# A change to a kernel

A Trainium2 kernel in Tile. Each change is traced through the code before it is run; then its result is given, and at the end why.

## The inputs

From the reference program:

~~~python
kernel_name = 'mk_cond_seq_d1_seqx_r2_a43de0'
~~~

The reference program's inputs, by name, type and shape:

~~~text
x: float32 [16, 512, 512]
cond_1024: float32 [16, 512]
mask_BxSxSx11_ik0: int32 [16, 512, 512, 11]
L0_cond_W_self: float32 [512, 1024]
L0_cond_b_self: float32 [512]
L0_cond_w_bias: float32 [11]
L0_cond_b_bias: float32 []
L0_cond_Wq: float32 [2, 512, 512]
L0_cond_bq: float32 [2, 512]
L0_cond_Wk: float32 [2, 512, 512]
L0_cond_bk: float32 [2, 512]
L0_cond_Wout: float32 [2, 16, 32, 512]
L0_cond_bout: float32 [2, 512]
~~~

## The kernel

This version passes the check below.

~~~python
from contextlib import ExitStack
import concourse.bass as bass
import concourse.tile as tile
from concourse import mybir
from concourse._compat import with_exitstack
F32 = mybir.dt.float32
I32 = mybir.dt.int32
AF = mybir.ActivationFunctionType
ALU = mybir.AluOpType
AX = mybir.AxisListType
P = 128
NEG = -9000000000000000.0
@with_exitstack
def gat_kernel(
    ctx: ExitStack,
    tc: tile.TileContext,
    xT,
    xn,
    xkvT,
    qT,
    adj,
    wsT,
    b_self,
    b_row,
    w_bias,
    b_bias,
    wq,
    bq,
    wkT,
    bk,
    woT,
    bout,
    out,
):
    nc = tc.nc
    B, F, N = xT.shape
    NG, L = adj.shape[3], adj.shape[4]
    H, DH = 16, 32
    C = F // P
    HL = P // DH
    NT = N // P
    BM = B * NG
    S = 2 * NG
    W = H * S
    R = P // 2
    SCALE = float(1.0 / DH**0.5)
    PSUM = bass.MemoryType.PSUM
    DRAM = bass.MemoryType.DRAM
    const = ctx.enter_context(tc.tile_pool(name="const", bufs=1))
    dram = ctx.enter_context(tc.tile_pool(name="dram", bufs=1, space=DRAM))
    load = ctx.enter_context(tc.tile_pool(name="load", bufs=2))
    sfp = ctx.enter_context(tc.tile_pool(name="sfp", bufs=3))
    msk = ctx.enter_context(tc.tile_pool(name="msk", bufs=2))
    ps_s = ctx.enter_context(tc.tile_pool(name="ps_s", bufs=2, space=PSUM))
    ps_acc = ctx.enter_context(tc.tile_pool(name="ps_acc", bufs=4, space=PSUM))
    ctx.enter_context(tc.manual_schedule())
    ws_v = const.tile([P, C, F], F32, name="ws_v")
    qw = const.tile([P, C, B], F32, name="qw")
    bo = const.tile([P, C], F32, name="bo")
    wb_sb = const.tile([P, L], F32, name="wb_sb")
    bb_sb = const.tile([P, 1], F32, name="bb_sb")
    kvn = const.tile([P, C, BM], F32, name="kvn")
    g0 = const.tile([P, C, W], F32, name="g0")
    zero = const.tile([32, P], F32, name="zero")
    cq_d = dram.tile([B, H, 2, NG], F32, name="cq_d")
    vw_d = dram.tile([2, BM, F], F32, name="vw_d")
    bd_d = dram.tile([B, 32, HL, 2, C, DH], F32, name="bd_d")
    g_d = dram.tile([C * C, P, B - 2, W // C], F32, name="g_d")
    g1_d = dram.tile([C * C, P, W // C], F32, name="g1_d")
    nz_d = dram.tile([B, N], F32, name="nz_d")
    xs, xns, rss, adjs, nzs, sfs, cqs, gs, vds = {}, {}, {}, {}, {}, {}, {}, {}, {}
    adds, fulls, wts, outs, held, sf_ps, conds, prods = {}, {}, {}, [], [None], {}, {}, {}
    def load_x(b):
        xs[b] = load.tile([P, C, N], F32, tag="x", name=f"x{b}", bufs=4)
        nc.sync.dma_start(xs[b], xT[b].rearrange("(c p) n -> p c n", p=P))
    def load_xn(b, h):
        t = xns[b, h] = load.tile([P, 2, F], F32, tag="xn", name=f"xn{b}_{h}")
        nc.sync.dma_start(t, xn[b].rearrange("(p j) f -> p j f", j=4)[:, 2 * h : 2 * h + 2])
    def load_adj(b, h):
        t = adjs[b, h] = load.tile([P, 2, S * L], I32, tag="adj", name=f"adj{b}_{h}", bufs=3)
        nc.sync.dma_start(
            t, adj[b, h * 2 * P : (h + 1) * 2 * P].rearrange("(t p) d m l -> p t (d m l)", p=P)
        )
    def load_cq(b):
        cqs[b] = load.tile([P, H // 2, S], F32, tag="cq", name=f"cq{b}")
        for a in range(2):
            nc.sync.dma_start(
                cqs[b][bass.ts(a, R)].rearrange("p h m -> p (h m)"),
                cq_d[b : b + 1, bass.ts(a, H // 2)].rearrange("b h d m -> b (h d m)").partition_broadcast(R),
            )
    def load_keys(b):
        gs[b] = gp.tile([P, C, W], F32, tag="g", name=f"g{b}")
        src = g1_d if b == 1 else g_d[:, :, b - 2]
        nc.sync.dma_start(gs[b].rearrange("p c (a w) -> p (c a) w", a=C), src.rearrange("x p w -> p x w"))
    def load_values(b):
        vds[b] = gp.tile([P, HL, 2, C, DH], F32, tag="vd", name=f"vd{b}", bufs=1)
        for q in range(4):
            nc.sync.dma_start(vds[b][bass.ts(q, 32)], bd_d[b])
    bb = bd_d.rearrange("b r e i c g -> b r e i (c g)")
    def clear_blocks(zero):
        for e in range(HL):
            for i in range(2):
                j = (e * S) // 32 + i
                lo, hi = max(e * S, 32 * j) - 32 * j, min(e * S + S, 32 * j + 32) - 32 * j
                for a, z in ((0, lo), (hi, 32)):
                    if a < z:
                        nc.sync.dma_start(
                            bb[:, a:z, e, i].rearrange("b r w -> r b w"),
                            zero[: z - a].unsqueeze(1).to_broadcast([z - a, B, P]),
                        )
    def blocks():
        vv = vw_d.rearrange("d (b m) (e w) -> d b m e w", m=NG, e=HL)
        for e in range(HL):
            for i in range(2):
                j = (e * S) // 32 + i
                for d in range(2):
                    lo = max(e * S + d * NG, 32 * j)
                    hi = min(e * S + (d + 1) * NG, 32 * j + 32)
                    if lo < hi:
                        m, r = lo - e * S - d * NG, lo - 32 * j
                        nc.sync.dma_start(bb[:, r : r + hi - lo, e, i], vv[d, :, m : m + hi - lo, e])
    def row_sum(b, j):
        if j == 0:
            rss[b] = msk.tile([P, 4], F32, tag="rs", name=f"rs{b}")
        t = xns[b, j // 2]
        nc.scalar.activation(t[:, j % 2], t[:, j % 2], AF.Identity, accum_out=rss[b][:, j : j + 1])
    def row_mask(b, queue=nc.sync):
        t = msk.tile([P, 4], F32, tag="nz4", name=f"nz4_{b}")
        nc.vector.tensor_scalar(t, rss[b], 0.0, None, ALU.not_equal)
        queue.dma_start(nz_d[b].rearrange("(p j) -> p j", j=4), t)
    def load_nz(b, queue=nc.sync):
        nzs[b] = load.tile([P, N], F32, tag="nz", name=f"nz{b}")
        queue.dma_start(nzs[b], nz_d[b : b + 1].partition_broadcast(P))
    def row_sums(b):
        t = rss[b] = load.tile([P, 2, F], F32, tag="xn", name=f"rx{b}")[:, 0]
        nc.gpsimd.tensor_add(t, xs[b][:, 0], xs[b][:, 1])
        for k in range(2, C):
            nc.gpsimd.tensor_add(t, t, xs[b][:, k])
    def row_flags(b):
        ps = ps_acc.tile([P, 512], F32, tag="acc", name=f"ps_nz{b}")
        nc.tensor.matmul(ps[:, :N], ones, rss[b], start=True, stop=True)
        nzs[b] = load.tile([P, N], F32, tag="nz", name=f"nz{b}")
        nc.vector.tensor_scalar(nzs[b], ps[:, :N], 0.0, None, ALU.not_equal)
    def self_feat(b, f, h, parts=((0, range(C)), (1, range(C)))):
        lo, hi = max(NG, h * N // 2), (h + 1) * N // 2
        for i, ks in parts:
            if (i, ks[0]) == (0, 0):
                if (f, h) == (0, 0):
                    sfs[b] = sfp.tile([P, C, N], F32, tag="sf", name=f"sf{b}")
                    nc.scalar.copy(sfs[b][:, :, :NG], kvn[:, :, bass.ts(b, NG)])
                held[0] = ps_acc.tile([P, 512], F32, tag="acc", name=f"ps_sf{b}_{f}{h}")
            for k in ks:
                for a in range(2):
                    nc.tensor.matmul(
                        held[0][bass.ts(a, R), i * N // 2 : i * N // 2 + hi - lo],
                        ws_v[:, k, bass.ds((2 * f + i) * P + a * R, R)], xs[b][:, k, lo:hi],
                        start=(k == 0), stop=(k == C - 1),
                    )
            if (i, ks[-1]) == (1, C - 1):
                sf_ps[b, f, h] = held[0]
    def self_copy(b, f, h):
        lo, hi = max(NG, h * N // 2), (h + 1) * N // 2
        ps = sf_ps.pop((b, f, h))
        for i in range(2):
            nc.vector.scalar_tensor_tensor(
                sfs[b][:, 2 * f + i, lo:hi], nzs[b][:, lo:hi], qw[:, 2 * f + i, b : b + 1],
                ps[:, i * N // 2 : i * N // 2 + hi - lo], ALU.mult, ALU.add,
            )
    def mask_mul(b, h):
        a = adjs[b, h]
        p = prods[b, h] = msk.tile([P, 2 * S, L], F32, tag="prod", name=f"prod{b}_{h}", bufs=1)
        nc.scalar.copy(p.rearrange("p m l -> p (m l)"), a.rearrange("p t m -> p (t m)"))
        nc.gpsimd.tensor_mul(p, p, wb_sb.unsqueeze(1).to_broadcast([P, 2 * S, L]))
    def mask_count(b, h):
        a = adjs[b, h]
        cond = conds[b, h] = msk.tile([P, 2 * S], F32, tag="cond", name=f"cond{b}_{h}")
        nc.vector.tensor_reduce(cond, a.rearrange("p t (m l) -> p (t m) l", l=L), AX.X, ALU.add)
        nc.vector.tensor_scalar(cond, cond, 0.0, NEG, ALU.is_le, ALU.mult)
    def mask_add(b, h):
        nm = 2 * S
        lb = msk.tile([P, nm], F32, tag="lb", name=f"lb{b}_{h}")
        nc.vector.tensor_reduce(lb, prods.pop((b, h)), AX.X, ALU.add)
        add = msk.tile([P, nm], F32, tag="add", name=f"add{b}_{h}")
        nc.vector.scalar_tensor_tensor(add, conds.pop((b, h)), bb_sb, lb, ALU.add, ALU.add)
        both = adds[b, h] = msk.tile([P, 2, 2, S], F32, tag="both", name=f"both{b}_{h}")
        for a in range(2):
            for g in range(2):
                nc.scalar.copy(
                    both[bass.ts(a, R), :, g], add[bass.ts(g, R)].rearrange("p (t m) -> p t m", t=2)
                )
    def full_add(b, nt):
        f = fulls[b, nt] = msk.tile([P, H * S], F32, tag="full", name=f"full{b}_{nt}").rearrange(
            "p (g h m) -> p g h m", g=2, m=S
        )
        shape = [P, 2, H // 2, S]
        nc.gpsimd.tensor_add(
            f, cqs[b].unsqueeze(1).to_broadcast(shape),
            adds[b, nt // 2][:, nt % 2].unsqueeze(2).to_broadcast(shape),
        )
    def scores(b, nt, g, ps):
        keys = gs[b].rearrange("p c (a w) -> p c a w", a=2)
        for k in range(C):
            for a in range(2):
                nc.tensor.matmul(
                    ps[bass.ts(a, R), g, : W // 2], sfs[b][:, k, bass.ds(nt * P + g * R, R)], keys[:, k, a],
                    start=(k == 0), stop=(k == C - 1),
                )
    full = [P, 2, H, NG]
    def weigh(b, nt, ps):
        pw = ps[:, :, : W // 2]
        p4 = pw.rearrange("p a (h m) -> p a h m", m=NG)
        nc.vector.tensor_add(pw, pw, fulls.pop((b, nt)).rearrange("p g h m -> p g (h m)"))
        mx = soft.tile([P, 2, H], F32, tag="mx", name=f"mx{b}_{nt}")
        nc.vector.tensor_reduce(mx, p4, AX.X, ALU.max)
        s = soft.tile(full, F32, tag="s", name=f"s{b}_{nt}", bufs=3)
        nc.vector.tensor_sub(s, p4, mx.unsqueeze(3).to_broadcast(full))
        return s
    def expo(s):
        sw = s.rearrange("p a h m -> p (a h m)")
        nc.scalar.activation(sw, sw, AF.Exp)
    def weigh_half(b, nt, ps, s, a):
        pw = ps[:, a, : W // 2]
        p3 = pw.rearrange("p (h m) -> p h m", m=NG)
        f = fulls[b, nt].rearrange("p g h m -> p g (h m)")[:, a]
        nc.vector.tensor_add(pw, pw, f)
        mx = soft.tile([P, H], F32, tag="mxh", name=f"mx{b}_{nt}{a}")
        nc.vector.tensor_reduce(mx, p3, AX.X, ALU.max)
        nc.vector.tensor_sub(s[:, a], p3, mx.unsqueeze(2).to_broadcast([P, H, NG]))
        nc.scalar.activation(s[:, a], s[:, a], AF.Exp)
    def turn_half(b, nt, s, a):
        sm = soft.tile([P, H], F32, tag="smh", name=f"sm{b}_{nt}{a}")
        nc.vector.tensor_reduce(sm, s[:, a], AX.X, ALU.add)
        nc.vector.reciprocal(sm, sm)
        nc.vector.tensor_mul(s[:, a], s[:, a], sm.unsqueeze(2).to_broadcast([P, H, NG]))
        nc.vector.transpose(
            wts[b][:, nt, bass.ts(a, W // 2)], s[:, a].rearrange("p h m -> p (h m)")
        )
    def normal(b, nt, s):
        sm = soft.tile([P, 2, H], F32, tag="sm", name=f"sm{b}_{nt}")
        nc.vector.tensor_reduce(sm, s, AX.X, ALU.add)
        nc.vector.reciprocal(sm, sm)
        nc.gpsimd.tensor_mul(s, s, sm.unsqueeze(3).to_broadcast(full))
    def turn(b, nt, s):
        if nt == 0:
            wts[b] = work.tile([P, NT, W], F32, tag="wt", name=f"wt{b}")
        nc.vector.transpose(wts[b][:, nt], s.rearrange("p a h m -> p (a h m)"))
    def attend(b, n, banks, tiles=slice(0, NT)):
        wt = wts[b][:, tiles].rearrange("p t (g w) -> p (t g) w", g=2)
        for i in range(2):
            for e in range(HL):
                j = n * HL * S // 32 + e * S // 32 + i
                for q in range(4):
                    r = bass.ts(q, 32)
                    nc.tensor.matmul(
                        banks[q][bass.ts(e, DH)].rearrange("p (t n) -> p t n", n=32),
                        vds[b][r, e, i, q // 2 * 2 + n], wt[r, :, bass.ts(j, 32)],
                        start=(i == 0), stop=(i == 1),
                    )
    def nodes(t, q):
        return t.rearrange("p c (t q n) -> p (c t) q n", q=2, n=32)[:, :, q]
    def finish(b, o, ns, banks):
        for q in range(4):
            c = bass.ds(q // 2 * 2 + ns[0], len(ns))
            nc.vector.tensor_add(
                nodes(o[:, c], q % 2), banks[q].rearrange("p (a n) -> p a n", n=32),
                nodes(sfs[b][:, c], q % 2),
            )
        for n in ns:
            for k in (n, n + 2):
                nc.scalar.activation(o[:, k], o[:, k], AF.Relu, bias=bo[:, k : k + 1])
    def residual(b, c, o):
        nc.gpsimd.tensor_add(o[:, c], o[:, c], xs[b][:, c])
        outs.append((b, c, o))
    def store():
        for b, c, o in outs:
            nc.sync.dma_start(out[b, bass.ts(c, P)], o[:, c])
        outs.clear()
    with tc.tile_pool(name="setup", bufs=1) as sp:
        wq_sb = sp.tile([P, 2, C, F], F32, name="wq_sb")
        wo_sb = sp.tile([P, 2, C, F], F32, name="wo_sb")
        khT = sp.tile([P, 2 * C, BM], F32, name="khT")
        kvT = sp.tile([P, C, BM], F32, name="kvT")
        q_sb = sp.tile([P, C, B], F32, name="q_sb")
        sel = sp.tile([P, B], F32, name="sel")
        bs_sb = sp.tile([P, C], F32, name="bs_sb")
        bk_sb = sp.tile([P, 2, C], F32, name="bk_sb")
        bq_sb = sp.tile([P, 2, C], F32, name="bq_sb")
        bo_sb = sp.tile([P, 2, C], F32, name="bo_sb")
        bqw = sp.tile([P, 2, C], F32, name="bqw")
        bqbd = sp.tile([P, 2, C, DH], F32, name="bqbd")
        ones = sp.tile([P, P], F32, name="ones")
        br_sb = sp.tile([P, F], F32, name="br_sb")
        ws_q = load.tile([P, C, F], F32, tag="x", name="ws_q", bufs=4)
        wk_sb = [sfp.tile([P, C, F], F32, tag="sf", name=f"wk{d}") for d in range(2)]
        with tc.tile_pool(name="setup_k", bufs=1) as sk:
            xkv = sk.tile([P, C, BM], F32, name="xkv")
            nzk = sk.tile([P, BM], F32, name="nzk")
            rsk = sk.tile([P, BM], F32, name="rsk")
            nc.vector.memset(ones, 1.0)
            ps_q = ps_s.tile([P, 2, 512], F32, tag="s", name="ps_q4")
            nc.vector.memset(ps_q[:, 0], 0.0)
            nc.vector.memset(bqbd, 0.0)
            nc.gpsimd.memset(zero, 0.0)
            nc.gpsimd.memset(sel, 0.0)
            for k in range(C):
                nc.gpsimd.affine_select(
                    out=sel, in_=sel, pattern=[[-1, B]], compare_op=ALU.not_equal, fill=1.0,
                    base=-k * DH, channel_multiplier=1,
                )
            warm = ps_acc.tile([P, 512], F32, tag="acc", name="ps_warm")
            for _ in range(8):
                nc.tensor.matmul(warm[:, :P], ones, ones, start=True, stop=True)
            def rows(sb, src):
                nc.sync.dma_start(sb, src.rearrange("(c p) f -> p c f", p=P))
            def kv_rows(k, n):
                rows(xkv[:, k : k + n], xkvT[k * P : (k + n) * P])
                rows(ws_v[:, k : k + n], wsT[k * P : (k + n) * P])
            kv_rows(0, 1)
            kv_rows(1, 1)
            nc.sync.dma_start(q_sb, qT)
            rows(ws_q, wsT[F:])
            kv_rows(2, 1)
            kv_rows(3, 1)
            nc.sync.dma_start(bs_sb, b_self)
            for d in range(2):
                rows(wk_sb[d], wkT[d])
            nc.sync.dma_start(bk_sb, bk)
            for d in range(2):
                rows(wq_sb[:, d], wq[d])
            nc.sync.dma_start(br_sb, b_row.partition_broadcast(P))
            load_x(0)
            nc.sync.dma_start(wb_sb, w_bias.partition_broadcast(P))
            load_adj(0, 0)
            nc.sync.dma_start(bq_sb, bq)
            nc.sync.dma_start(bb_sb, b_bias.partition_broadcast(P))
            nc.sync.dma_start(bo_sb, bout)
            for d in range(2):
                rows(wo_sb[:, d], woT[d])
            load_x(1)
            load_adj(0, 1)
            nc.gpsimd.tensor_add(rsk, xkv[:, 0], xkv[:, 1])
            for k in range(2, C):
                nc.gpsimd.tensor_add(rsk, rsk, xkv[:, k])
            kv_ps = [ps_acc.tile([P, 512], F32, tag="acc", name=f"ps_kv{fc}") for fc in range(C)]
            def kv_terms(fc, k):
                nc.tensor.matmul(
                    kv_ps[fc][:, :BM], ws_v[:, k, bass.ts(fc, P)], xkv[:, k],
                    start=(k == 0), stop=(k == C - 1),
                )
            for k in range(2):
                for fc in range(C):
                    kv_terms(fc, k)
            for k in range(C):
                nc.tensor.matmul(
                    ps_q[bass.ds(k * DH, B), 0], q_sb[:, k], ws_q[:, k], start=True, stop=True
                )
            q4 = sk.tile([P, F], F32, name="q4")
            nc.scalar.copy(q4, ps_q[:, 0])
            for fc in range(C):
                kv_terms(fc, 2)
            nc.tensor.matmul(ps_q[:, 1, :BM], ones, rsk, start=True, stop=True)
            nc.vector.tensor_scalar(nzk, ps_q[:, 1, :BM], 0.0, None, ALU.not_equal)
            ps = ps_s.tile([P, 2, 512], F32, tag="s", name="ps_q")
            for c in range(C):
                nc.tensor.matmul(
                    ps[:, c % 2, c // 2 * B : (c // 2 + 1) * B], q4[:, bass.ts(c, P)], sel,
                    start=True, stop=True,
                )
            nc.vector.tensor_copy(
                qw.rearrange("p (i a) b -> p a i b", a=2),
                ps[:, :, : 2 * B].rearrange("p a (i b) -> p a i b", b=B),
            )
            for fc in range(C):
                kv_terms(fc, 3)
            for fc in range(C):
                qp = sk.tile([P, B, NG], F32, tag="qp", name=f"qp{fc}", bufs=4)
                engine = nc.gpsimd if fc else nc.vector
                engine.tensor_mul(
                    qp, nzk.rearrange("p (b m) -> p b m", m=NG),
                    qw[:, fc].unsqueeze(2).to_broadcast([P, B, NG]),
                )
                nc.vector.tensor_add(
                    kvn[:, fc], kv_ps[fc][:, :BM], qp.rearrange("p b m -> p (b m)")
                )
                nc.scalar.activation(kvT[:, fc], kvn[:, fc], AF.Identity, bias=bs_sb[:, fc : fc + 1])
            row_sums(0)
            def key_rows(d, jc):
                ps = ps_acc.tile([P, 512], F32, tag="acc", name=f"ps_k{d}{jc}")
                for k in range(C):
                    nc.tensor.matmul(
                        ps[:, :BM], wk_sb[d][:, k, bass.ts(jc, P)], kvT[:, k],
                        start=(k == 0), stop=(k == C - 1),
                    )
                nc.scalar.activation(
                    khT[:, d * C + jc], ps[:, :BM], AF.Identity, bias=bk_sb[:, d, jc : jc + 1],
                )
            def bias_terms(d, c):
                t = msk.tile([P, H * S], F32, tag="full", name=f"bqt{d}{c}")[:, :F]
                nc.vector.scalar_tensor_tensor(
                    t, wq_sb[:, d, c], 1.0, br_sb, ALU.mult, ALU.mult, accum_out=bqw[:, d, c : c + 1],
                )
            def biases():
                nc.vector.tensor_add(bqw, bqw, bq_sb)
                for hl in range(HL):
                    nc.vector.tensor_scalar(
                        bqbd[bass.ts(hl, DH), :, :, hl], bqw[bass.ts(hl, DH)], SCALE, None, ALU.mult
                    )
                nc.vector.tensor_add(bo, bo_sb[:, 0], bo_sb[:, 1])
                nc.vector.tensor_add(bo, bo, bs_sb)
        with tc.tile_pool(name="setup_g", bufs=4) as sg:
            def bias_scores(d):
                ps = ps_acc.tile([P, 512], F32, tag="acc", name=f"ps_c{d}")
                for c in range(C):
                    nc.tensor.matmul(
                        ps[bass.ts(c, DH), :BM], bqbd[:, d, c], khT[:, d * C + c],
                        start=True, stop=True,
                    )
                t = msk.tile([P, H * S], F32, tag="full", name=f"c{d}")[:, :BM]
                nc.scalar.copy(t, ps[:, :BM])
                for c in range(C):
                    nc.gpsimd.dma_start(
                        cq_d[:, bass.ts(c, HL), d].rearrange("b h m -> h b m"),
                        t[c * DH : c * DH + HL].rearrange("p (b m) -> p b m", m=NG),
                    )
            def values(t, ds, k):
                rows = min(P, BM - t * P)
                if k == 0:
                    held[0] = ps_acc.tile([P, 512], F32, tag="acc", name=f"ps_v{t}{ds[0]}")
                ps = held[0]
                for i, d in enumerate(ds):
                    nc.tensor.matmul(
                        ps[bass.ds(i * rows, rows)], kvT[:, k, bass.ds(t * P, rows)], wo_sb[:, d, k],
                        start=(k == 0), stop=(k == C - 1),
                    )
                if k == C - 1:
                    v = msk.tile([P, H * S], F32, tag="full", name=f"v{t}{ds[0]}")[:, :F].rearrange(
                        "p (e c g) -> p e c g", c=C, g=DH
                    )
                    nc.vector.tensor_copy(v, ps.rearrange("p (c e g) -> p e c g", c=C, g=DH))
                    for i, d in enumerate(ds):
                        nc.gpsimd.dma_start(
                            vw_d[d, bass.ds(t * P, rows)],
                            v[bass.ds(i * rows, rows)].rearrange("p e c g -> p (e c g)"),
                        )
            stages = {}
            HB = B // 2
            def keys(runs):
                pairs = [ps_s.tile([P, 2, 512], F32, tag="s", name=f"ps_g{runs[0]}{i}") for i in range(2)]
                at = 0
                for fc, hg, d, lo, hi in runs:
                    n = (hi - lo) * HB * NG
                    for hl in range(HL):
                        r = bass.ts(hl, DH)
                        nc.tensor.matmul(
                            pairs[hl // 2][:, hl % 2, at : at + n], wq_sb[r, d, hg, bass.ts(fc, P)],
                            khT[r, d * C + hg, lo * HB * NG : hi * HB * NG], start=True, stop=True,
                        )
                    at += n
                at = 0
                for fc, hg, d, lo, hi in runs:
                    n = (hi - lo) * HB * NG
                    if (fc, hg) not in stages:
                        stages[fc, hg] = sg.tile([P, B, HL, 2, NG], F32, tag="st", name=f"st{fc}{hg}")
                    st = stages[fc, hg]
                    for half in range(2):
                        to = st[:, lo * HB : hi * HB, bass.ts(half, 2), d].rearrange("p b h m -> p h b m")
                        of = pairs[half][:, :, at : at + n].rearrange("p h (b m) -> p h b m", m=NG)
                        if half == 0:
                            nc.scalar.activation(to, of, AF.Copy, scale=SCALE)
                        else:
                            nc.vector.tensor_scalar(to, of, SCALE, None, ALU.mult)
                    at += n
                    if d == 1 and hi == 2:
                        nc.sync.dma_start(
                            g0[:, fc, bass.ts(hg, W // C)], st[:, 0].rearrange("p h d m -> p (h d m)")
                        )
                        nc.sync.dma_start(g1_d[C * fc + hg], st[:, 1].rearrange("p h d m -> p (h d m)"))
                        nc.sync.dma_start(g_d[C * fc + hg], st[:, 2:])
            def self_step(b, f, h, i, k):
                self_feat(b, f, h, ((i, (k, k + 1)),))
                if (i, k) == (1, C - 2):
                    self_copy(b, f, h)
            other = [(biases, ()), (row_flags, (0,)), (bias_scores, (0,)), (bias_scores, (1,))]
            other += [(self_step, (0, 0, 0, i, k)) for i in range(2) for k in (0, 2)]
            other += [(values, (t, (d,), k)) for t in range(2) for d in range(2) for k in range(C)]
            other += [(values, (2, (0, 1), k)) for k in range(C)] + [(row_flags, (1,))]
            other += [(self_step, (0, 1, 0, i, k)) for i in range(2) for k in (0, 2)]
            halves = [(fc, hg, d, i) for fc in range(C) for hg in range(C) for d in range(2) for i in range(2)]
            bursts = []
            for n in range(0, len(halves), 3):
                runs = []
                for fc, hg, d, i in halves[n : n + 3]:
                    if runs and runs[-1][:3] == (fc, hg, d):
                        runs[-1] = (fc, hg, d, runs[-1][3], i + 1)
                    else:
                        runs.append((fc, hg, d, i, i + 1))
                bursts.append(runs)
            rest = [(d, hg) for hg in range(C) for d in range(2)]
            first = None
            done = 0
            for n, runs in enumerate(bursts):
                for i in range(len(rest)):
                    if i < (3 if n == 0 else 1) or any(fc == 0 and (d, hg) == rest[0] for fc, hg, d, _, _ in runs):
                        key_rows(*rest.pop(0))
                keys(runs)
                if rest:
                    for d in range(2):
                        bias_terms(d, n)
                    continue
                first = n if first is None else first
                while done * (len(bursts) - first) < (n + 1 - first) * len(other):
                    f, args = other[done]
                    f(*args)
                    done += 1
                if n == 6:
                    mask_count(0, 0)
                if n == 7:
                    mask_mul(0, 0)
                if n == 9:
                    mask_add(0, 0)
                    load_cq(0)
                if n == 11:
                    row_sums(1)
                if n == 13:
                    mask_count(0, 1)
                if n == 15:
                    mask_mul(0, 1)
                if n == 18:
                    full_add(0, 0)
    soft = ctx.enter_context(tc.tile_pool(name="soft", bufs=2))
    gp = ctx.enter_context(tc.tile_pool(name="gp", bufs=2))
    work = ctx.enter_context(tc.tile_pool(name="work", bufs=2))
    gs[0] = g0
    with tc.manual_schedule():
        load_keys(1)
        prev = None
        o = None
        banks = None
        for b in range(B):
            def ahead(nt):
                if nt < 2:
                    return ((b, nt, 1),)
                return ((b + 1, 0, 0), (b + 1, 1, 0)) if nt == 3 and b + 1 < B else ()
            for nt in range(NT):
                store()
                if nt == 1:
                    if b + 1 < B:
                        load_adj(b + 1, 0)
                        load_cq(b + 1)
                    if b == 0:
                        clear_blocks(zero)
                        blocks()
                if nt == 2:
                    load_values(b)
                    if b + 1 in rss and b > 0:
                        load_nz(b + 1)
                    if 0 < b < B - 1:
                        load_keys(b + 1)
                    if b + 2 < B:
                        load_x(b + 2)
                    if b + 1 < B:
                        load_adj(b + 1, 1)
                    if b + 2 < B:
                        load_xn(b + 2, 0)
                        load_xn(b + 2, 1)
                if prev is not None:
                    normal(*prev)
                ps = ps_s.tile([P, 2, 512], F32, tag="s", name=f"ps_s{b}_{nt}")
                for part in ahead(nt):
                    self_feat(*part)
                if nt == 2 and b > 0:
                    banks = [ps_acc.tile([P, 512], F32, tag="acc", name=f"ps_o{b - 1}_{q}") for q in range(4)]
                    for n in range(2):
                        attend(b - 1, n, [t[:, bass.ts(n, N // 2)] for t in banks])
                    o = work.tile([P, C, N], F32, tag="o", name=f"o{b - 1}")
                    finish(b - 1, o, (0, 1), banks)
                for g in range(2):
                    scores(b, nt, g, ps)
                if nt == 0 and b > 0:
                    mask_mul(b, 1)
                    mask_count(b, 1)
                if nt == 1:
                    mask_add(b, 1)
                if nt == 2 and b + 1 < B:
                    mask_mul(b + 1, 0)
                    mask_count(b + 1, 0)
                if nt == 3 and b + 1 < B:
                    mask_add(b + 1, 0)
                last = b == B - 1
                for part in ahead(nt):
                    self_copy(*part)
                if last and nt == NT - 1:
                    s = soft.tile(full, F32, tag="s", name=f"s{b}_{nt}", bufs=3)
                    weigh_half(b, nt, ps, s, 0)
                    turn(*prev)
                    weigh_half(b, nt, ps, s, 1)
                else:
                    s = weigh(b, nt, ps)
                    expo(s)
                    if prev is not None:
                        turn(*prev)
                if nt < NT - 1:
                    full_add(b, nt + 1)
                elif b + 1 < B:
                    full_add(b + 1, 0)
                if nt >= 2 and b > 0:
                    residual(b - 1, 2 * nt - 4, o)
                    residual(b - 1, 2 * nt - 3, o)
                if 0 < b < B - 1 and nt < 2:
                    row_sum(b + 1, 2 * nt)
                    row_sum(b + 1, 2 * nt + 1)
                    if nt == 1:
                        row_mask(b + 1)
                prev = (b, nt, s)
        store()
        b = B - 1
        turn_half(*prev, 0)
        turn_half(*prev, 1)
        o = work.tile([P, C, N], F32, tag="o", name=f"o{b}")
        out_b = out[b].rearrange("(c p) n -> p c n", p=P)
        most = [ps_acc.tile([P, 512], F32, tag="acc", name=f"ps_o{b}_{q}") for q in range(4)]
        pairs = [ps_s.tile([P, 2, 512], F32, tag="s", name=f"ps_o{b}_{q}_2") for q in range(2)]
        rest = [pairs[q // 2][:, q % 2] for q in range(4)]
        parts = []
        for lo, hi, banks in ((0, NT - 1, most), (NT - 1, NT, rest)):
            width = (hi - lo) * R
            parts.append((slice(2 * lo, 2 * hi), slice(lo * P, hi * P), width, banks))
            for n in range(2):
                attend(b, n, [t[:, bass.ts(n, width)] for t in banks], slice(lo, hi))
        for ts, ns, width, banks in parts:
            for q in range(4):
                c = bass.ds(q // 2 * 2, 2)
                def of(t):
                    return t[:, c].rearrange("p c (t q n) -> p c t q n", q=2, n=32)[:, :, ts, q % 2]
                nc.vector.tensor_add(
                    of(o), banks[q][:, : 2 * width].rearrange("p (c t n) -> p c t n", c=2, n=32), of(sfs[b])
                )
            for c in range(C):
                nc.scalar.activation(o[:, c, ns], o[:, c, ns], AF.Relu, bias=bo[:, c : c + 1])
        ns = parts[0][1]
        for c in range(3):
            nc.gpsimd.tensor_add(o[:, c, ns], o[:, c, ns], xs[b][:, c, ns])
            nc.sync.dma_start(out_b[:, c, ns], o[:, c, ns])
        ns = parts[1][1]
        nc.vector.tensor_add(o[:, :, ns], o[:, :, ns], xs[b][:, :, ns])
        nc.sync.dma_start(out_b[:, :, ns], o[:, :, ns])
        ns = parts[0][1]
        nc.vector.tensor_add(o[:, 3, ns], o[:, 3, ns], xs[b][:, 3, ns])
        nc.sync.dma_start(out_b[:, 3, ns], o[:, 3, ns])
def kernel(**inputs):
    import numpy as np
    import concourse.bacc as bacc
    from concourse.bass_utils import run_bass_kernel_spmd
    given = {k: np.asarray(v) for k, v in inputs.items()}
    x = given["x"]
    mask = given["mask_BxSxSx11_ik0"]
    w = {k[len("L0_cond_"):]: v for k, v in given.items() if k.startswith("L0_cond_")}
    B, N, F = x.shape
    NG = 20
    def chunked(a):
        return np.moveaxis(a.reshape(*a.shape[:-1], F // P, P), -1, 0)
    host = {
        "xT": x.transpose(0, 2, 1),
        "xn": x,
        "xkvT": x[:, :NG].reshape(B * NG, F).T,
        "qT": chunked(given["cond_1024"]).transpose(0, 2, 1),
        "adj": np.stack([mask[:, :, :NG], mask[:, :NG].transpose(0, 2, 1, 3)], axis=2),
        "wsT": w["W_self"].T,
        "b_self": chunked(w["b_self"]),
        "b_row": w["b_self"].reshape(1, -1),
        "w_bias": w["w_bias"].reshape(1, -1),
        "b_bias": w["b_bias"].reshape(1, 1),
        "wq": w["Wq"],
        "bq": chunked(w["bq"]),
        "wkT": w["Wk"].transpose(0, 2, 1),
        "bk": chunked(w["bk"]),
        "woT": w["Wout"].reshape(2, F, F).transpose(0, 2, 1),
        "bout": chunked(w["bout"]),
    }
    nc = bacc.Bacc("TRN2", target_bir_lowering=False, num_devices=1)
    arrays, args = {}, []
    for name, a in host.items():
        a = np.ascontiguousarray(a)
        arrays[f"in_{name}"] = a
        args.append(nc.dram_tensor(f"in_{name}", a.shape, mybir.dt.from_np(a.dtype), kind="ExternalInput").ap())
    args.append(nc.dram_tensor("out_T", (B, F, N), F32, kind="ExternalOutput").ap())
    with tile.TileContext(nc) as tc:
        gat_kernel(tc, *args)
    r = run_bass_kernel_spmd(nc, [arrays], core_ids=[0])
    return np.ascontiguousarray(np.asarray(r.results[0]["out_T"]).transpose(0, 2, 1))
~~~

## The check

Each version is built for the chip and then run in the instruction-level simulator with its race detector on. The run must end, and the outputs must be finite and agree with the reference within bounds. A version can fail by a data race, a semaphore race, a deadlock, NaN or inf, wrong values, a read of memory that it has not written, or a refusal by the build. The simulator fills memory that was never written with NaN and refuses most reads of bytes that still belong to an earlier tile. Tile gives a tile its slot at its first write; tiles of one tag take their slots in the order in which the code first writes them, while other ready work may be reordered; a deadlock over slots is found when the kernel is built.

## Change 1, to the kernel above

~~~diff
--- before.py
+++ after.py
@@ -197,13 +197,16 @@
             f, cqs[b].unsqueeze(1).to_broadcast(shape),
             adds[b, nt // 2][:, nt % 2].unsqueeze(2).to_broadcast(shape),
         )
-    def scores(b, nt, g, ps):
+    def put_masks(b, nt, g, bank):
+        f = fulls[b, nt].rearrange("p g h m -> p g (h m)")
+        nc.tensor.matmul(bank[:, : W // 2], ident, f[:, g], start=True, stop=False)
+    def scores(b, nt, g, bank, start=True):
         keys = gs[b].rearrange("p c (a w) -> p c a w", a=2)
         for k in range(C):
             for a in range(2):
                 nc.tensor.matmul(
-                    ps[bass.ts(a, R), g, : W // 2], sfs[b][:, k, bass.ds(nt * P + g * R, R)], keys[:, k, a],
-                    start=(k == 0), stop=(k == C - 1),
+                    bank[bass.ts(a, R), : W // 2], sfs[b][:, k, bass.ds(nt * P + g * R, R)], keys[:, k, a],
+                    start=start and k == 0, stop=(k == C - 1),
                 )
     full = [P, 2, H, NG]
     def weigh(b, nt, ps):
@@ -218,11 +221,8 @@
     def expo(s):
         sw = s.rearrange("p a h m -> p (a h m)")
         nc.scalar.activation(sw, sw, AF.Exp)
-    def weigh_half(b, nt, ps, s, a):
-        pw = ps[:, a, : W // 2]
-        p3 = pw.rearrange("p (h m) -> p h m", m=NG)
-        f = fulls[b, nt].rearrange("p g h m -> p g (h m)")[:, a]
-        nc.vector.tensor_add(pw, pw, f)
+    def weigh_half(b, nt, bank, s, a):
+        p3 = bank[:, : W // 2].rearrange("p (h m) -> p h m", m=NG)
         mx = soft.tile([P, H], F32, tag="mxh", name=f"mx{b}_{nt}{a}")
         nc.vector.tensor_reduce(mx, p3, AX.X, ALU.max)
         nc.vector.tensor_sub(s[:, a], p3, mx.unsqueeze(2).to_broadcast([P, H, NG]))
@@ -244,7 +244,7 @@
         if nt == 0:
             wts[b] = work.tile([P, NT, W], F32, tag="wt", name=f"wt{b}")
         nc.vector.transpose(wts[b][:, nt], s.rearrange("p a h m -> p (a h m)"))
-    def attend(b, n, banks, tiles=slice(0, NT)):
+    def attend(b, n, banks, tiles=slice(0, NT), start=True, stop=True):
         wt = wts[b][:, tiles].rearrange("p t (g w) -> p (t g) w", g=2)
         for i in range(2):
             for e in range(HL):
@@ -254,7 +254,7 @@
                     nc.tensor.matmul(
                         banks[q][bass.ts(e, DH)].rearrange("p (t n) -> p t n", n=32),
                         vds[b][r, e, i, q // 2 * 2 + n], wt[r, :, bass.ts(j, 32)],
-                        start=(i == 0), stop=(i == 1),
+                        start=start and i == 0, stop=stop and i == 1,
                     )
     def nodes(t, q):
         return t.rearrange("p c (t q n) -> p (c t) q n", q=2, n=32)[:, :, q]
@@ -530,9 +530,19 @@
     soft = ctx.enter_context(tc.tile_pool(name="soft", bufs=2))
     gp = ctx.enter_context(tc.tile_pool(name="gp", bufs=2))
     work = ctx.enter_context(tc.tile_pool(name="work", bufs=2))
+    ident = ctx.enter_context(tc.tile_pool(name="one", bufs=1)).tile([P, P], F32, name="ident")
     gs[0] = g0
     with tc.manual_schedule():
         load_keys(1)
+        def side(t, lo, hi, q):
+            v = t[:, bass.ds(q // 2 * 2, 2)].rearrange("p c (t q n) -> p c t q n", q=2, n=32)
+            return v[:, :, 2 * lo : 2 * hi, q % 2]
+        def of_bank(bank, lo, hi):
+            return bank[:, : 2 * (hi - lo) * R].rearrange("p (c t n) -> p c t n", c=2, n=32)
+        def put_self(banks, lo, hi, q):
+            nc.tensor.matmul(
+                of_bank(banks[q], lo, hi), ident, side(biased, lo, hi, q), start=True, stop=False
+            )
         prev = None
         o = None
         banks = None
@@ -541,6 +551,12 @@
                 if nt < 2:
                     return ((b, nt, 1),)
                 return ((b + 1, 0, 0), (b + 1, 1, 0)) if nt == 3 and b + 1 < B else ()
+            if b == 1:
+                nc.gpsimd.memset(ident, 0.0)
+                nc.gpsimd.affine_select(
+                    out=ident, in_=ident, pattern=[[-1, P]], compare_op=ALU.not_equal, fill=1.0,
+                    base=0, channel_multiplier=1,
+                )
             for nt in range(NT):
                 store()
                 if nt == 1:
@@ -563,9 +579,16 @@
                     if b + 2 < B:
                         load_xn(b + 2, 0)
                         load_xn(b + 2, 1)
+                if b == B - 1 and nt == 2:
+                    full_add(b, NT - 1)
                 if prev is not None:
                     normal(*prev)
-                ps = ps_s.tile([P, 2, 512], F32, tag="s", name=f"ps_s{b}_{nt}")
+                final = b == B - 1 and nt == NT - 1
+                if final:
+                    ps = [ps_acc.tile([P, 512], F32, tag="acc", name=f"ps_s{b}_{nt}{g}") for g in range(2)]
+                else:
+                    pair = ps_s.tile([P, 2, 512], F32, tag="s", name=f"ps_s{b}_{nt}")
+                    ps = [pair[:, g] for g in range(2)]
                 for part in ahead(nt):
                     self_feat(*part)
                 if nt == 2 and b > 0:
@@ -574,8 +597,16 @@
                         attend(b - 1, n, [t[:, bass.ts(n, N // 2)] for t in banks])
                     o = work.tile([P, C, N], F32, tag="o", name=f"o{b - 1}")
                     finish(b - 1, o, (0, 1), banks)
+                if final:
+                    o_last = gp.tile([P, C, W], F32, tag="g", name=f"o{b}")[:, :, :N]
+                    pair = ps_s.tile([P, 2, 512], F32, tag="s", name=f"ps_o{b}_0")
+                    most = [pair[:, q] for q in range(2)]
+                    most += [ps_acc.tile([P, 512], F32, tag="acc", name=f"ps_o{b}_{q}") for q in (2, 3)]
+                    put_self(most, 0, NT - 1, 0)
                 for g in range(2):
-                    scores(b, nt, g, ps)
+                    if final:
+                        put_masks(b, nt, g, ps[g])
+                    scores(b, nt, g, ps[g], not final)
                 if nt == 0 and b > 0:
                     mask_mul(b, 1)
                     mask_count(b, 1)
@@ -586,21 +617,30 @@
                     mask_count(b + 1, 0)
                 if nt == 3 and b + 1 < B:
                     mask_add(b + 1, 0)
-                last = b == B - 1
                 for part in ahead(nt):
                     self_copy(*part)
-                if last and nt == NT - 1:
+                if b == B - 1 and nt < 2:
+                    if nt == 0:
+                        biased = work.tile([P, C, N], F32, tag="o", name="biased")
+                    for c in (2 * nt, 2 * nt + 1):
+                        nc.scalar.activation(biased[:, c], sfs[b][:, c], AF.Identity, bias=bo[:, c : c + 1])
+                if final:
                     s = soft.tile(full, F32, tag="s", name=f"s{b}_{nt}", bufs=3)
-                    weigh_half(b, nt, ps, s, 0)
+                    weigh_half(b, nt, ps[0], s, 0)
                     turn(*prev)
-                    weigh_half(b, nt, ps, s, 1)
+                    weigh_half(b, nt, ps[1], s, 1)
                 else:
-                    s = weigh(b, nt, ps)
+                    s = weigh(b, nt, pair)
                     expo(s)
                     if prev is not None:
                         turn(*prev)
                 if nt < NT - 1:
-                    full_add(b, nt + 1)
+                    if (b, nt + 1) not in fulls:
+                        full_add(b, nt + 1)
+                    if b == B - 1 and nt < 2:
+                        ns = slice(nt * (N - P), N)
+                        for c in (2 * nt, 2 * nt + 1):
+                            nc.gpsimd.tensor_add(biased[:, c, ns], biased[:, c, ns], xs[b][:, c, ns])
                 elif b + 1 < B:
                     full_add(b + 1, 0)
                 if nt >= 2 and b > 0:
@@ -616,37 +656,36 @@
         b = B - 1
         turn_half(*prev, 0)
         turn_half(*prev, 1)
-        o = work.tile([P, C, N], F32, tag="o", name=f"o{b}")
         out_b = out[b].rearrange("(c p) n -> p c n", p=P)
-        most = [ps_acc.tile([P, 512], F32, tag="acc", name=f"ps_o{b}_{q}") for q in range(4)]
-        pairs = [ps_s.tile([P, 2, 512], F32, tag="s", name=f"ps_o{b}_{q}_2") for q in range(2)]
-        rest = [pairs[q // 2][:, q % 2] for q in range(4)]
-        parts = []
-        for lo, hi, banks in ((0, NT - 1, most), (NT - 1, NT, rest)):
+        pair = ps_s.tile([P, 2, 512], F32, tag="s", name=f"ps_o{b}_0_2")
+        rest = [pair[:, q] for q in range(2)]
+        rest += [ps_acc.tile([P, 512], F32, tag="acc", name=f"ps_o{b}_{q}_2") for q in (2, 3)]
+        for lo, hi, banks, first in ((0, NT - 1, most, 1), (NT - 1, NT, rest, 0)):
+            for q in range(first, 4):
+                put_self(banks, lo, hi, q)
             width = (hi - lo) * R
-            parts.append((slice(2 * lo, 2 * hi), slice(lo * P, hi * P), width, banks))
             for n in range(2):
-                attend(b, n, [t[:, bass.ts(n, width)] for t in banks], slice(lo, hi))
-        for ts, ns, width, banks in parts:
-            for q in range(4):
-                c = bass.ds(q // 2 * 2, 2)
-                def of(t):
-                    return t[:, c].rearrange("p c (t q n) -> p c t q n", q=2, n=32)[:, :, ts, q % 2]
-                nc.vector.tensor_add(
-                    of(o), banks[q][:, : 2 * width].rearrange("p (c t n) -> p c t n", c=2, n=32), of(sfs[b])
-                )
-            for c in range(C):
-                nc.scalar.activation(o[:, c, ns], o[:, c, ns], AF.Relu, bias=bo[:, c : c + 1])
-        ns = parts[0][1]
-        for c in range(3):
-            nc.gpsimd.tensor_add(o[:, c, ns], o[:, c, ns], xs[b][:, c, ns])
-            nc.sync.dma_start(out_b[:, c, ns], o[:, c, ns])
-        ns = parts[1][1]
-        nc.vector.tensor_add(o[:, :, ns], o[:, :, ns], xs[b][:, :, ns])
-        nc.sync.dma_start(out_b[:, :, ns], o[:, :, ns])
-        ns = parts[0][1]
-        nc.vector.tensor_add(o[:, 3, ns], o[:, 3, ns], xs[b][:, 3, ns])
-        nc.sync.dma_start(out_b[:, 3, ns], o[:, 3, ns])
+                attend(b, n, [t[:, bass.ts(n, width)] for t in banks], slice(lo, hi), False, n == 1)
+        def end(lo, hi, banks, q):
+            nc.vector.tensor_max(side(o_last, lo, hi, q), of_bank(banks[q], lo, hi), side(xs[b], lo, hi, q))
+        def send(c, lo, hi):
+            nc.sync.dma_start(out_b[:, c : c + 2, lo * P : hi * P], o_last[:, c : c + 2, lo * P : hi * P])
+        for q in range(2):
+            end(0, NT - 1, most, q)
+        send(0, 0, NT - 1)
+        for q in (2, 3):
+            for n in range(2):
+                nc.scalar.activation(
+                    side(o_last, 0, NT - 1, q)[:, n], of_bank(most[q], 0, NT - 1)[:, n], AF.Relu
+                )
+        for n in (2, 3):
+            ns = slice(0, (NT - 1) * P)
+            nc.gpsimd.tensor_add(o_last[:, n, ns], o_last[:, n, ns], xs[b][:, n, ns])
+        send(2, 0, NT - 1)
+        for q in range(4):
+            end(NT - 1, NT, rest, q)
+            if q % 2:
+                send(q - 1, NT - 1, NT)
 def kernel(**inputs):
     import numpy as np
     import concourse.bacc as bacc
~~~

### Trace

1. Hunks in order.
 - `put_masks` is new: an identity matmul into a score bank. `scores` takes a bank and a start flag.
 - `weigh_half` loses its add of `fulls`. `attend` gains start and stop flags.
 - `ident` [128,128] gets pool "one"; it is filled at b == 1.
 - `side`, `of_bank` and `put_self` are new.
 - At b = B-1: an early `full_add(b, 3)`, the last scores in two "acc" tiles, `o_last` in tag "g", and `most` opened early.
 - `biased` is put in tag "o", written at nt 0 and 1.
 - The tail is rewritten with `tensor_max`, Relu on q 2 and 3, and new stores.

2. Sizes. `values` has t = 2 with two 64-row halves, so BM = 320 and B = 16. S = 40, W = 640, and NT = 4 with N = 512. `ident` adds 512 bytes per partition. The late pools sum to roughly 189,500 bytes against about 212,990, so space is not close. PSUM stays at 2 x 2 + 4 = 8 banks.

3. Is `ident` written before it is read? `memset` and `affine_select` run on GpSimd at b == 1 with value p - i and fill 1.0 where it is zero, which gives the diagonal. The first reads are at b = 15, nt = 3. Its SBUF may overlap the closed setup pools, but it is first written after them, and Tile tracks the releases.

4. Does `put_masks` match the score layout? A score bank g holds partition a*64 + r, columns 320 wide. `fulls` is viewed as p g (h m), so `f[:, g]` is [128, 320], which is what the removed add used. ident.T @ f gives f exactly; 0 times -9e15 is a zero, not NaN. `start=True` clears the bank's bits in all four quadrants and sets columns 0..319. The score matmuls then have `start=start and k == 0` with start False, so they add. A masked entry stays near -9e15 because scores are far below its fp32 spacing of about 1e9. An unmasked entry only changes its summation order.

5. Is `fulls[15, 3]` ready, and does its slot free? The early call at nt = 2 reads `adds[15, 1]`, made by `mask_add(15, 1)` at nt = 1, and `cqs[15]`. Tag "full" has two slots: full15_2 is live, full15_1 was read by `weigh` at nt = 1. So full15_3 takes the latter. The test `(b, nt + 1) not in fulls` then skips a second write at nt = 2. At nt = 0 and 1 the key is absent, so those are still made.

6. `biased`, first trip nt = 0. `self_copy(15, 0, 1)` precedes the activations of chunks 0 and 1; half 0 came at b = 14, nt = 3, and columns 0..19 by the `kvn` copy. All 512 columns are written. Then x is added over slice(0, 512). At nt = 1, chunks 2 and 3 follow `self_copy(15, 1, 1)`, and x is added only over slice(384, 512). So chunks 0 and 1 hold sf+bo+x everywhere, while chunks 2 and 3 hold x only in the last tile.

7. Tag "o", two slots: the order is o12, o13, biased, o14. `biased` takes o12's slot, whose last stores were issued at b = 14, nt = 0. o14 takes o13's slot, with its last stores issued at b = 15, nt = 0, before o14's first write at nt = 2. The old o15 is gone, so nothing evicts `biased`.

8. `o_last` in tag "g", two slots: g1 to g15, then `o_last` as the sixteenth. It takes g14's slot; g14 was last read by the scores of b = 14, nt = 3. First write is `end` in the tail. No cycle.

9. PSUM "s" slots at the end. ps_s15_1 and ps_s15_2 are the occupants. The early `put_self(most, 0, 3, 0)` takes ps_s15_1's slot, read out by `weigh` at nt = 1. The tail's ps_o15_0_2 takes ps_s15_2's, read by `weigh` at nt = 2. "acc": ps_o14_0..3 are released by `finish(14)` at nt = 2. Then ps_s15_30, ps_s15_31, ps_o15_2 and ps_o15_3 fill four slots in write order. ps_o15_2_2 and ps_o15_3_2 wait for the two `weigh_half` reads, already ahead in the Vector queue and not dependent on those matmuls. No wait points back.

10. `put_self` shapes. For lo, hi = 0, 3: bank[:, :384] as [128, 2, 6, 32]; `side` gives chunks q//2*2 and +1, t 0..5, half q % 2, the same shape. For 3, 4: 128 columns as [128, 2, 2, 32] and t 6..7. Both are under 512 columns and inside one bank. The stationary operand and the moving operand are fp32 in SBUF, the moving one with three free dims.

11. Accumulation of `attend`. For the first part n = 0 covers columns 0..191, n = 1 covers 192..383; for the second, 64 each. `start` is False throughout, and the single start matmul in each bank is `put_self`: q 0 early, q 1..3 by `range(first, 4)`, and all four for `rest`. Nothing later clears those bits. Stop is given only for n == 1, i == 1 in each quadrant; the Trainium skill's PSUM page says the last flag has no effect on data. The partition quadrant q selects nodes (q % 2)*32 and head half q // 2, as `side` does.

12. Can PE writes collide? `attend` uses row quadrant q only for bank q, so within one call different 32-row tiles never share a bank. New is a K = 128 matmul followed by a 32-row tile into the same bank. The Trainium skill's PSUM page reports collisions for writes from different row tiles of one tiling mode. Here the first matmul occupies all rows, including the tile's own, and matmuls start and complete in program order per the TensorE page. The skill does not state the mixed case outright, so a small doubt stays. `scores` after `put_masks` uses K = 128 both times, only column tiles differ.

13. Tail values. Chunks 0, 1: max(attn+sf+bo+x, x) = relu(attn+sf+bo)+x. Chunks 2, 3, columns 0..383: Relu of the bank, then GpSimd adds x from SBUF, touching no PSUM. Last tile: all q use the max, and step 6 put x in there. `end` has one PSUM and one SBUF input and an SBUF output, which Vector allows.

14. Coverage of stores. `send(0, 0, 3)` follows q 0 and 1; `send(2, 0, 3)` follows both Relu pairs and the adds. In the last loop q = 1 sends chunks 0..1 and q = 3 sends 2..3, columns 384..511. All 4 x 512 columns are written once, each after its writers.

15. Names. `pair` is replaced in the final trip, but `weigh(b, nt, pair)` runs only in the other branch. `last` is gone and no reader is left. `biased` is a local bound before `put_self` is called.

16. Weighing. No fault was followed to a failure. The riskiest new access is `attend` adding without a start onto `put_self`; `start=True` in `put_self` over the same 2*width columns closes it, leaving only the mixed row-size doubt of step 12. The forecast is a pass.

Verdict before the run: it passes the check (chance of passing: 83 in 100).

### Result

The version passed the check. It also gave the right result on a Trainium2 chip.

## Why change 1 passed

A near version read memory that it had not written, or went out of bounds:

~~~text
RuntimeError: Attempt to read data for sbuf tensor o15_6150 (id: 701) accessed memory that's potentially conflicting with
  - g14_5357 (line 92, id: 622)
~~~

From that version to this one:

~~~diff
--- before.py
+++ after.py
@@ -599,5 +599,5 @@
                     finish(b - 1, o, (0, 1), banks)
                 if final:
-                    o = gp.tile([P, C, W], F32, tag="g", name=f"o{b}")[:, :, :N]
+                    o_last = gp.tile([P, C, W], F32, tag="g", name=f"o{b}")[:, :, :N]
                     pair = ps_s.tile([P, 2, 512], F32, tag="s", name=f"ps_o{b}_0")
                     most = [pair[:, q] for q in range(2)]
@@ -668,7 +668,7 @@
                 attend(b, n, [t[:, bass.ts(n, width)] for t in banks], slice(lo, hi), False, n == 1)
         def end(lo, hi, banks, q):
-            nc.vector.tensor_max(side(o, lo, hi, q), of_bank(banks[q], lo, hi), side(xs[b], lo, hi, q))
+            nc.vector.tensor_max(side(o_last, lo, hi, q), of_bank(banks[q], lo, hi), side(xs[b], lo, hi, q))
         def send(c, lo, hi):
-            nc.sync.dma_start(out_b[:, c : c + 2, lo * P : hi * P], o[:, c : c + 2, lo * P : hi * P])
+            nc.sync.dma_start(out_b[:, c : c + 2, lo * P : hi * P], o_last[:, c : c + 2, lo * P : hi * P])
         for q in range(2):
             end(0, NT - 1, most, q)
@@ -677,9 +677,9 @@
             for n in range(2):
                 nc.scalar.activation(
-                    side(o, 0, NT - 1, q)[:, n], of_bank(most[q], 0, NT - 1)[:, n], AF.Relu
+                    side(o_last, 0, NT - 1, q)[:, n], of_bank(most[q], 0, NT - 1)[:, n], AF.Relu
                 )
         for n in (2, 3):
             ns = slice(0, (NT - 1) * P)
-            nc.gpsimd.tensor_add(o[:, n, ns], o[:, n, ns], xs[b][:, n, ns])
+            nc.gpsimd.tensor_add(o_last[:, n, ns], o_last[:, n, ns], xs[b][:, n, ns])
         send(2, 0, NT - 1)
         for q in range(4):
~~~

The easiest place to break is the name `o` in the final trip, b = 15, nt = 3. `o` still holds o14, made at nt = 2. After the final branch, `residual(b - 1, 2 * nt - 4, o)` and `residual(b - 1, 2 * nt - 3, o)` must still add x to chunks 2 and 3 of o14, and `outs` keeps that tile for the last `store()`.

This version binds the new tile as `o_last = gp.tile(...)`, so `o` is untouched. `o_last` is first written by `end`, in the tail.

The near version wrote `o = gp.tile(...)` on that line. The same two calls then received o15, which nothing had written. The message shows this: a read of `o15_6150` conflicts with `g14_5357`. Tag "g" has two slots, o15 follows g1 to g15, and so falls on g14's slot. The message does not name the reader; the GpSimd add in `residual` is likely, since its input is the first read of `o` in code order.

The rule is the checker's: it refuses most reads of bytes that still belong to an earlier tile, as it did this one. The rebinding comes from the code. In the kernel before the change, `o` was bound to the last batch's tile only after the loop and its last `store()`, which protected the calls.

The trace in hindsight. Partly reached. Step 8's "First write is `end` in the tail" is true and holds the key fact, but no step followed `residual` in the final trip. Step 15 checked `pair`, `last` and `biased`, and passed over `o`, the name that mattered.

One number is off. Step 4: "fp32 spacing of about 1e9"; 9e15 lies just under 2^53, so the spacing is 2^29, about 5.4e8. The conclusion stands.

Step 12 left open whether a 128-row matmul followed by 32-row tiles in one bank may collide. The version gave the right result on the chip, so no harm showed in that run.

To carry over. When an output tile is allocated earlier, inside a loop trip, check each later use of its variable in that trip, since calls for the previous batch may still need the old tile under the same name.
